# Three-layer embedding interaction network with a dense top, 512 examples

A Trainium2 kernel in raw Bass, and a series of changes to it. Each change is traced through the code, then its result is given.

The kernel handles 512 examples in 16 chunks of 32. For each chunk the Pool queue gathers embedding rows into `gat`, and the sync queue stores them in `x0_rows` and loads them back, spread over partitions, into `x0base`, `spread0` and `spread`. The vector engine multiplies fields with fields, or with `x1` or `x2`, into the eight-slot ring `prod`; for the groups in `SPLIT` the scalar engine makes a float32r `high` part and the remainder goes to `low`, while the tensor engine sums all groups into `z0`, `z1` and `z2`. The scalar engine applies bias and relu into `x1`, `x2`, `r01` and `r2`, the vector engine reduces `r01` and `r2` to logits, and a dense head ends the kernel. Hand-overs are semaphore waits; many of their counts come from `NUMBER`, `DONE`, the split numbers or the chunk number.

## The inputs

The reference program's inputs, by name, type and shape:

~~~text
dense_ctx: float32 [512, 16]
ids: int32 [512, 39]
tbl_0: float32 [12500, 16]
tbl_1: float32 [12500, 16]
tbl_2: float32 [1000, 16]
tbl_3: float32 [1250, 16]
tbl_4: float32 [12500, 16]
tbl_5: float32 [125000, 16]
tbl_6: float32 [1000, 16]
tbl_7: float32 [1250, 16]
tbl_8: float32 [1250, 16]
tbl_9: float32 [1000, 16]
tbl_10: float32 [1250, 16]
tbl_11: float32 [1000, 16]
tbl_12: float32 [12500, 16]
tbl_13: float32 [12500, 16]
tbl_14: float32 [12500, 16]
tbl_15: float32 [1250, 16]
tbl_16: float32 [1000, 16]
tbl_17: float32 [12500, 16]
tbl_18: float32 [1000, 16]
tbl_19: float32 [125000, 16]
tbl_20: float32 [12500, 16]
tbl_21: float32 [1250, 16]
tbl_22: float32 [12500, 16]
tbl_23: float32 [125000, 16]
tbl_24: float32 [125000, 16]
tbl_25: float32 [1250, 16]
tbl_26: float32 [1000, 16]
tbl_27: float32 [1250, 16]
tbl_28: float32 [1000, 16]
tbl_29: float32 [1250, 16]
tbl_30: float32 [125000, 16]
tbl_31: float32 [1250, 16]
tbl_32: float32 [12500, 16]
tbl_33: float32 [125000, 16]
tbl_34: float32 [1000, 16]
tbl_35: float32 [1250, 16]
tbl_36: float32 [125000, 16]
tbl_37: float32 [12500, 16]
tbl_38: float32 [12500, 16]
W_top1: float32 [272, 512]
b_top1: float32 [512]
W_top2: float32 [512, 256]
b_top2: float32 [256]
W_top3: float32 [256, 1]
L0_rec_w0: float32 [39, 39, 128]
L0_rec_w1: float32 [39, 64, 128]
L0_rec_w2: float32 [39, 64, 128]
L0_rec_b0: float32 [128]
L0_rec_b1: float32 [128]
L0_rec_b2: float32 [128]
~~~

## The kernel

This version passes the check below.

~~~python
from contextlib import ExitStack
import numpy as np
import concourse.bass as bass
from concourse import mybir
P = 128
B = 512
F = 39
D = 16
S = 128
HALF = S // 2
DENSE = 16
H1, H2 = 512, 256
CB = 32
N = CB * D
NCH = B // CB
QUAD = 32
FPT = P // QUAD
GAT = -(-F // FPT)
LAST = (F - FPT * (GAT - 1)) * QUAD
GBUF = 3
DELTAS = (F + 1) // 2
DPT = P // F
T0 = -(-DELTAS // DPT)
R0 = DPT * F
R0_LAST = (DPT - (DPT * T0 - DELTAS)) * F
ROWS = F + FPT * (-(-(DELTAS - 1) // FPT))
G0 = -(-T0 // 2)
G1 = GAT
RING = 8
HRING = 4
EARLY = 6
LAST_EARLY = 4
RELU0_AFTER = (2, 2, 4)
PIECES = ((0, 3), (3, 6), (6, 10))
SPLIT = {"L0": (1,), "L2": (1, 3, 6, 8), "L1": (1, 3, 5, 7, 9)}
ON_DVE = {}
FIRST_GATHERS = {("L1", 1): 3, ("L1", 4): 3, ("L1", 7): 4}
GATHERS_AFTER = {("L0", 0): 2, ("L2", 1): 4, ("L1", 2): 2, ("L2", 6): 2}
ALU = mybir.AluOpType
ACT = mybir.ActivationFunctionType
AX = mybir.AxisListType
F32 = mybir.dt.float32
F32R = mybir.dt.float32r
I32 = mybir.dt.int32
def early_of(i):
    return LAST_EARLY if i == NCH - 1 else EARLY
def stages_of(i):
    out = []
    early = early_of(i)
    if i < NCH:
        out.append((i, "L0", range(G0)))
    if i >= 1:
        out.append((i - 1, "L2", range(early)))
    if i < NCH:
        out.append((i, "L1", range(G1)))
    if i >= 1:
        out.append((i - 1, "L2", range(early, G1)))
    return out
def finish_order(kind, gs):
    out = []
    for g in gs:
        if g not in SPLIT[kind]:
            out.append(g)
        if g - 1 in gs and g - 1 in SPLIT[kind]:
            out.append(g - 1)
    if gs[-1] in SPLIT[kind]:
        out.append(gs[-1])
    return out
STAGES = [x for i in range(NCH + 1) for x in stages_of(i)]
ORDER = [(c, kind, g) for c, kind, gs in STAGES for g in gs]
NUMBER = {x: n + 1 for n, x in enumerate(ORDER)}
DONE = {x: n + 1 for n, x in enumerate((c, kind, g) for c, kind, gs in STAGES for g in finish_order(kind, gs))}
SPLITS = [x for x in ORDER if x[2] in SPLIT[x[1]]]
SPLIT_NUMBER = {x: n + 1 for n, x in enumerate(SPLITS)}
POOL_NUMBER = {x: n + 1 for n, x in enumerate(x for x in SPLITS if x[1:] not in ON_DVE)}
DVE_NUMBER = {x: n + 1 for n, x in enumerate(x for x in SPLITS if x[1:] in ON_DVE)}
LOWS_AFTER = {}
for i in range(NCH + 1):
    for c, kind, gs in stages_of(i):
        for g in gs:
            if (c, kind, g) in DVE_NUMBER:
                at = NUMBER[c, kind, g] + ON_DVE[kind, g]
                if i >= NCH - 1:
                    at = min(at, NUMBER[c, kind, gs[-1]])
                LOWS_AFTER.setdefault(at, []).append((c, kind, g))
def slot(c, kind, g):
    return (NUMBER[c, kind, g] - 1) % RING
def split_slot(c, kind, g):
    return (SPLIT_NUMBER[c, kind, g] - 1) % HRING
def shape_of(kind, g):
    if kind == "L0":
        return (R0_LAST, 1) if g == G0 - 1 else (R0, 2)
    return (LAST, 2) if g == G1 - 1 else (P, 2)
def whole(kind):
    return [g for g in range(G1) if g not in SPLIT[kind]]
def gathers_after(i, kind, g):
    return FIRST_GATHERS.get((kind, g), 0) if i == 0 else GATHERS_AFTER.get((kind, g), 0)
def stage_end(c, kind):
    return max(DONE[c, kind, g] for g in range(G0 if kind == "L0" else G1))
def tower_kernel(nc, ids, offsets, table, w0a, w0b, w1, w1_split, w2, w2_split, biases, wt1, bt1, wt2, bt2, wt3, ctxT, out):
    with ExitStack() as ctx:
        def sb(name, shape, dt=F32):
            return ctx.enter_context(nc.sbuf_tensor(name, shape, dt))
        def psum(name, shape, dt=F32):
            return ctx.enter_context(nc.psum_tensor(name, shape, dt))
        def sem(name):
            return ctx.enter_context(nc.semaphore(name))
        ids_sb = sb("ids_sb", [P, NCH, GAT], I32)
        offsets_sb = sb("offsets_sb", [P, GAT], I32)
        index = sb("index", [P, NCH, GAT], I32)
        gat = sb("gat", [P, GBUF, GAT, D])
        x0_dram = nc.dram_tensor("x0_rows", [NCH, ROWS, N], F32, kind="Internal")
        x0base = sb("x0base", [R0, N])
        spread0 = sb("spread0", [P, T0, N])
        spread = sb("spread", [P, 2, G1, N])
        w0_sb = sb("w0_sb", [R0, T0, S])
        w1_sb = sb("w1_sb", [P, 2 * len(whole("L1")), S])
        w2_sb = sb("w2_sb", [P, 2 * len(whole("L2")), S])
        high_w = {k: sb(f"high_w_{k}", [P, 2 * len(SPLIT[k]), S], F32R) for k in SPLIT}
        low_w = {k: sb(f"low_w_{k}", [P, 2 * len(SPLIT[k]), S], F32R) for k in SPLIT}
        wide1, wide2 = 2 * len(SPLIT["L1"]) * S, 2 * len(SPLIT["L2"]) * S
        n1, n2 = -(-wide1 // N), -(-wide2 // N)
        w1_part = spread[:, 1, 0:n1, :].rearrange("p g n -> p (g n)")[:, 0:wide1]
        w2_part = spread[:, 1, n1:n1 + n2, :].rearrange("p g n -> p (g n)")[:, 0:wide2]
        bias_sb = sb("bias_sb", [S, 3])
        prod = sb("prod", [P, RING, 2, N])
        w0_mirror = prod[0:R0, 0, :, :].rearrange("p k n -> p (k n)")[:, 0:T0 * S]
        high = sb("high", [P, HRING, 2, N], F32R)
        low = sb("low", [P, HRING, 2, N], F32R)
        r01 = sb("r01", [P, N])
        r2 = sb("r2", [P, N])
        logit01 = sb("logit01", [P, B])
        logit2 = sb("logit2", [P, B])
        ctx_sb = sb("ctx_sb", [DENSE, B])
        wt1_sb = sb("wt1_sb", [P, 2, H1])
        wt1c_sb = sb("wt1c_sb", [DENSE, H1])
        bt1_sb = sb("bt1_sb", [P, H1 // P])
        wt2_sb = sb("wt2_sb", [P, H1 // P, H2])
        bt2_sb = sb("bt2_sb", [P, H2 // P])
        wt3_sb = sb("wt3_sb", [P, H2 // P])
        y_sb = sb("y_sb", [1, B])
        h1 = spread0[:, 0:H1 // P, :]
        h2 = spread0[:, H1 // P:H1 // P + H2 // P, :]
        base = psum("base", [P, N])
        x1 = psum("x1", [P, 2, N])
        x2 = psum("x2", [P, 2, N])
        z0 = psum("z0", [P, N])
        z1 = psum("z1", [P, N])
        z2 = psum("z2", [P, N])
        h1_sum = (z0, x1[:, 0, :], x1[:, 1, :], base)
        h2_sum = (z1, x2[:, 0, :])
        ids_in = sem("ids_in")
        index_ready = sem("index_ready")
        w0_in = sem("w0_in")
        w1_in = sem("w1_in")
        w2_in = sem("w2_in")
        bias_in = sem("bias_in")
        top_in = sem("top_in")
        gathered = [sem(f"gathered{b}") for b in range(GBUF)]
        x0_stored = [sem(f"x0_stored{b}") for b in range(2)]
        base_in = sem("base_in")
        base_ready = sem("base_ready")
        spread0_first = sem("spread0_first")
        spread0_in = sem("spread0_in")
        spread_in = [[sem(f"spread_in{p}_{b}") for b in range(2)] for p in range(len(PIECES))]
        w0_folded = sem("w0_folded")
        high_w_ready = sem("high_w_ready")
        low_w_ready = sem("low_w_ready")
        prod_done = sem("prod_done")
        high_ready = sem("high_ready")
        pool_low = sem("pool_low")
        dve_low = sem("dve_low")
        mm_done = sem("mm_done")
        x1_ready = sem("x1_ready")
        x2_ready = sem("x2_ready")
        r0_ready = sem("r0_ready")
        r1_ready = sem("r1_ready")
        r2_ready = sem("r2_ready")
        summed01 = sem("summed01")
        summed2 = sem("summed2")
        h1_done = sem("h1_done")
        h1_ready = sem("h1_ready")
        h2_done = sem("h2_done")
        h2_ready = sem("h2_ready")
        y_done = sem("y_done")
        y_ready = sem("y_ready")
        out_written = sem("out_written")
        block = ctx.enter_context(nc.Block())
        @block.sync
        def _(sp):
            def store_x0(c):
                sp.wait_ge(gathered[c % GBUF], 16 * GAT * (c // GBUF + 1))
                done = x0_stored[c % 2]
                first = x0_dram[c, 0:1, 0:1]
                full = GAT - 1
                sp.dma_start(bass.AP(first.tensor, first.offset, [[D, P], [FPT * N, full], [1, D]]),
                             gat[:, c % GBUF, 0:full, :]).then_inc(done, 16)
                tail = x0_dram[c, FPT * full:FPT * full + 1, 0:1]
                sp.dma_start(bass.AP(tail.tensor, tail.offset, [[D, LAST], [1, D]]),
                             gat[0:LAST, c % GBUF, full, :]).then_inc(done, 16)
                again = x0_dram[c, F:F + 1, 0:1]
                many = (ROWS - F) // FPT
                sp.dma_start(bass.AP(again.tensor, again.offset, [[D, P], [FPT * N, many], [1, D]]),
                             gat[:, c % GBUF, 0:many, :]).then_inc(done, 16)
            def load_base(c):
                sp.wait_ge(x0_stored[c % 2], 48 * (c // 2 + 1))
                if c >= 1:
                    sp.wait_ge(base_ready, c)
                row = x0_dram[c, 0:1, 0:1]
                for j in range(DPT):
                    sp.dma_start(x0base[j * F:(j + 1) * F, :], bass.AP(row.tensor, row.offset, [[N, F], [1, N]])
                                 ).then_inc(base_in, 16)
            def load_spread0(c, at, end, done):
                if c >= 1:
                    sp.wait_ge(prod_done, NUMBER[c - 1, "L0", G0 - 1])
                for j in range(DPT):
                    many = min(end, DELTAS - j * T0) - at
                    row = x0_dram[c, j * T0 + at:j * T0 + at + 1, 0:1]
                    src = bass.AP(row.tensor, row.offset, [[N, F], [1, many * N]])
                    sp.dma_start(spread0[j * F:(j + 1) * F, at:at + many, :].rearrange("p t n -> p (t n)"), src
                                 ).then_inc(done, 16)
            def load_spread(c, p):
                at, end = PIECES[p]
                if c == 1 and p == 0:
                    sp.wait_ge(low_w_ready, 3)
                if c >= 2:
                    sp.wait_ge(prod_done, NUMBER[c - 2, "L2", end - 1])
                for q in range(FPT):
                    many = min(end, F - q * G1) - at
                    row = x0_dram[c, q * G1 + at:q * G1 + at + 1, 0:1]
                    src = bass.AP(row.tensor, row.offset, [[0, QUAD], [1, many * N]])
                    sp.dma_start(spread[q * QUAD:(q + 1) * QUAD, c % 2, at:at + many, :].rearrange("p g n -> p (g n)"),
                                 src).then_inc(spread_in[p][c % 2], 16)
            sp.dma_start(ids_sb[:, :, :], ids).then_inc(ids_in, 16)
            sp.dma_start(offsets_sb[:, :], offsets).then_inc(ids_in, 16)
            sp.dma_start(w0_sb[:, :, :], w0a).then_inc(w0_in, 16)
            sp.dma_start(w0_mirror, w0b).then_inc(w0_in, 16)
            sp.dma_start(bias_sb[:, :], biases).then_inc(bias_in, 16)
            sp.dma_start(w1_part, w1_split).then_inc(w1_in, 16)
            sp.dma_start(w2_part, w2_split).then_inc(w2_in, 16)
            sp.dma_start(w1_sb[:, :, :], w1).then_inc(w1_in, 16)
            sp.dma_start(w2_sb[:, :, :], w2).then_inc(w2_in, 16)
            store_x0(0)
            load_base(0)
            load_spread0(0, 0, 2, spread0_first)
            load_spread0(0, 2, T0, spread0_in)
            for p in range(len(PIECES)):
                load_spread(0, p)
            store_x0(1)
            load_base(1)
            load_spread0(1, 0, T0, spread0_in)
            for p in range(len(PIECES)):
                load_spread(1, p)
            sp.dma_start(wt1_sb[:, :, :], wt1[0:2 * P, :].rearrange("(t p) n -> p t n", p=P)).then_inc(top_in, 16)
            sp.dma_start(wt1c_sb[:, :], wt1[2 * P:, :]).then_inc(top_in, 16)
            sp.dma_start(bt1_sb[:, :], bt1).then_inc(top_in, 16)
            sp.dma_start(wt2_sb[:, :, :], wt2.rearrange("(t p) n -> p t n", p=P)).then_inc(top_in, 16)
            sp.dma_start(bt2_sb[:, :], bt2).then_inc(top_in, 16)
            sp.dma_start(wt3_sb[:, :], wt3).then_inc(top_in, 16)
            sp.dma_start(ctx_sb[:, :], ctxT).then_inc(top_in, 16)
            store_x0(2)
            for i in range(1, NCH - 1):
                load_base(i + 1)
                load_spread0(i + 1, 0, T0, spread0_in)
                for p in range(len(PIECES)):
                    load_spread(i + 1, p)
                if i + 2 < NCH:
                    store_x0(i + 2)
            sp.wait_ge(y_ready, 1)
            sp.dma_start(out.rearrange("b o -> o b"), y_sb[:, :]).then_inc(out_written, 16)
            sp.wait_ge(out_written, 16)
        @block.gpsimd
        def _(pool):
            def gather(c, j):
                if j == 0 and c >= GBUF:
                    old = c - GBUF
                    pool.wait_ge(x0_stored[old % 2], 48 * (old // 2 + 1))
                rows = LAST if j == GAT - 1 else P
                pool.indirect_dma_start(
                    out=gat[0:rows, c % GBUF, j, :], out_offset=None, in_=table,
                    in_offset=bass.IndirectOffsetOnAxis(ap=index[0:rows, c, j:j + 1], axis=0),
                ).then_inc(gathered[c % GBUF], 16)
            def take_low(c, kind, g):
                pool.wait_ge(high_ready, SPLIT_NUMBER[c, kind, g])
                rows, k = shape_of(kind, g)
                h = split_slot(c, kind, g)
                pool.tensor_tensor(low[0:rows, h, 0:k, :], prod[0:rows, slot(c, kind, g), 0:k, :],
                                   high[0:rows, h, 0:k, :].bitcast(F32), ALU.subtract).then_inc(pool_low, 1)
            pool.wait_ge(ids_in, 32)
            pool.tensor_tensor(index[:, :, :], ids_sb[:, :, :],
                               offsets_sb[:, :].unsqueeze(1).to_broadcast([P, NCH, GAT]), ALU.add
                               ).then_inc(index_ready, 1)
            pool.wait_ge(index_ready, 1)
            for c in range(2):
                for j in range(GAT):
                    gather(c, j)
            for i in range(NCH + 1):
                ahead = [(i + 2, j) for j in range(GAT)] if i + 2 < NCH else []
                for c, kind, gs in stages_of(i):
                    for g in gs:
                        if (c, kind, g) in POOL_NUMBER:
                            take_low(c, kind, g)
                        for _ in range(gathers_after(i, kind, g)):
                            if ahead:
                                gather(*ahead.pop(0))
                assert not ahead
        @block.scalar
        def _(act):
            def split_weights(kind, rows, w):
                act.activation(high_w[kind][0:rows, :, :].rearrange("p t s -> p (t s)"), w, ACT.Copy
                               ).then_inc(high_w_ready, 1)
            def take_base(c):
                act.wait_ge(base_in, 16 * DPT * (c + 1))
                if c >= 1:
                    act.wait_ge(prod_done, NUMBER[c - 1, "L0", G0 - 1])
                act.activation(base[0:R0, :], x0base[:, :], ACT.Copy).then_inc(base_ready, 1)
            def take_high(c, kind, g):
                n = SPLIT_NUMBER[c, kind, g]
                act.wait_ge(prod_done, NUMBER[c, kind, g])
                if n > HRING:
                    act.wait_ge(mm_done, DONE[SPLITS[n - 1 - HRING]])
                rows, k = shape_of(kind, g)
                act.activation(high[0:rows, split_slot(c, kind, g), 0:k, :],
                               prod[0:rows, slot(c, kind, g), 0:k, :], ACT.Copy).then_inc(high_ready, 1)
            def copies(to, z, layer, tile, ready):
                if tile == 0:
                    parts = [(0, HALF, 0), (HALF, S, 0)]
                else:
                    parts = [(q * QUAD, (q + 1) * QUAD, (q + 1) % 2 * QUAD) for q in range(FPT)]
                for at, end, k in parts:
                    act.activation(to[at:end, tile, :], z[k:k + end - at, :], ACT.Relu,
                                   bias=bias_sb[k:k + end - at, layer:layer + 1]).then_inc(ready, 1)
            def relu0(c, part):
                if part == 0:
                    act.wait_ge(mm_done, stage_end(c, "L0"))
                    if c >= 1:
                        act.wait_ge(prod_done, NUMBER[c - 1, "L1", G1 - 1])
                if part < 2:
                    copies(x1, z0, 0, part, x1_ready)
                    return
                if c >= 1:
                    act.wait_ge(summed01, c)
                act.activation(r01[0:HALF, :], z0[HALF:S, :], ACT.Relu,
                               bias=bias_sb[HALF:S, 0:1]).then_inc(r0_ready, 1)
            def relu1(c, part):
                if part == 0:
                    act.wait_ge(mm_done, stage_end(c, "L1"))
                    if c >= 1:
                        act.wait_ge(prod_done, NUMBER[c - 1, "L2", G1 - 1])
                if part < 2:
                    copies(x2, z1, 1, part, x2_ready)
                    return
                act.activation(r01[HALF:S, :], z1[HALF:S, :], ACT.Relu,
                               bias=bias_sb[HALF:S, 1:2]).then_inc(r1_ready, 1)
            def relu2(c):
                act.wait_ge(mm_done, stage_end(c, "L2"))
                if c >= 1:
                    act.wait_ge(summed2, c)
                act.activation(r2[:, :], z2[:, :], ACT.Relu, bias=bias_sb[:, 2:3]).then_inc(r2_ready, 1)
            act.wait_ge(w0_folded, 1)
            split_weights("L0", R0, w0_sb[:, 2 * SPLIT["L0"][0]:2 * SPLIT["L0"][0] + 2, :].rearrange("p t s -> p (t s)"))
            act.wait_ge(w1_in, 32)
            split_weights("L1", P, w1_part)
            act.wait_ge(w2_in, 32)
            split_weights("L2", P, w2_part)
            act.wait_ge(bias_in, 16)
            take_base(0)
            for i in range(NCH + 1):
                if i >= 1:
                    for part in range(3):
                        relu1(i - 1, part)
                if i == NCH:
                    relu2(NCH - 2)
                for c, kind, gs in stages_of(i):
                    for g in gs:
                        if (c, kind, g) in SPLIT_NUMBER:
                            take_high(c, kind, g)
                        if kind == "L0" and g == G0 - 1 and i >= 2:
                            relu2(i - 2)
                        if kind == "L2" and i < NCH:
                            for part in range(3):
                                if g == RELU0_AFTER[part]:
                                    relu0(i, part)
                        if kind == "L1" and g == 3 and i + 1 < NCH:
                            take_base(i + 1)
                    if kind == "L0" and i == 0:
                        for part in range(3):
                            relu0(i, part)
            relu2(NCH - 1)
            act.wait_ge(top_in, 16 * 7)
            for m in range(H1 // P):
                act.wait_ge(h1_done, m + 1)
                act.activation(h1[:, m, :], h1_sum[m][:, :], ACT.Relu,
                               bias=bt1_sb[:, m:m + 1]).then_inc(h1_ready, 1)
            for m in range(H2 // P):
                act.wait_ge(h2_done, m + 1)
                act.activation(h2[:, m, :], h2_sum[m][:, :], ACT.Relu,
                               bias=bt2_sb[:, m:m + 1]).then_inc(h2_ready, 1)
            act.wait_ge(y_done, 1)
            act.activation(y_sb[:, :], z0[0:1, :], ACT.Copy).then_inc(y_ready, 1)
        @block.vector
        def _(dve):
            def free_slot(c, kind, g):
                n = NUMBER[c, kind, g] - RING
                if n < 1:
                    return
                old = ORDER[n - 1]
                if old in DVE_NUMBER:
                    dve.wait_ge(dve_low, DVE_NUMBER[old])
                elif old in POOL_NUMBER:
                    dve.wait_ge(pool_low, POOL_NUMBER[old])
                else:
                    dve.wait_ge(mm_done, DONE[old])
            def product0(c, g):
                if g == 0:
                    dve.wait_ge(base_ready, c + 1)
                    if c == 0:
                        dve.wait_ge(spread0_first, 16 * DPT)
                    else:
                        dve.wait_ge(spread0_in, 16 * DPT * (c + 1))
                if c == 0 and g == 1:
                    dve.wait_ge(spread0_in, 16 * DPT)
                free_slot(c, "L0", g)
                rows, k = shape_of("L0", g)
                dve.tensor_tensor(prod[0:rows, slot(c, "L0", g), 0:k, :], spread0[0:rows, 2 * g:2 * g + k, :],
                                  base[0:rows, :].unsqueeze(1).to_broadcast([rows, k, N]),
                                  ALU.mult).then_inc(prod_done, 1)
            def product(c, kind, g):
                x, ready = (x1, x1_ready) if kind == "L1" else (x2, x2_ready)
                if g == 0:
                    dve.wait_ge(ready, (2 + FPT) * (c + 1))
                for p, (at, _) in enumerate(PIECES):
                    if g == at and kind == "L1":
                        dve.wait_ge(spread_in[p][c % 2], 16 * FPT * (c // 2 + 1))
                free_slot(c, kind, g)
                rows, k = shape_of(kind, g)
                dve.tensor_tensor(prod[0:rows, slot(c, kind, g), :, :],
                                  spread[0:rows, c % 2, g, :].unsqueeze(1).to_broadcast([rows, k, N]),
                                  x[0:rows, :, :], ALU.mult).then_inc(prod_done, 1)
            def sum01(c):
                dve.wait_ge(r0_ready, c + 1)
                dve.wait_ge(r1_ready, c + 1)
                dve.tensor_reduce(logit01[:, c * CB:(c + 1) * CB], r01[:, :].rearrange("p (b d) -> p b d", d=D),
                                  AX.X, ALU.add).then_inc(summed01, 1)
            def sum2(c):
                dve.wait_ge(r2_ready, c + 1)
                dve.tensor_reduce(logit2[:, c * CB:(c + 1) * CB], r2[:, :].rearrange("p (b d) -> p b d", d=D),
                                  AX.X, ALU.add).then_inc(summed2, 1)
            def take_low(c, kind, g):
                dve.wait_ge(high_ready, SPLIT_NUMBER[c, kind, g])
                rows, k = shape_of(kind, g)
                h = split_slot(c, kind, g)
                dve.tensor_tensor(low[0:rows, h, 0:k, :], prod[0:rows, slot(c, kind, g), 0:k, :],
                                  high[0:rows, h, 0:k, :].bitcast(F32), ALU.subtract).then_inc(dve_low, 1)
            def split_weights(kind, rows, w, done):
                dve.wait_ge(high_w_ready, done)
                dve.tensor_tensor(low_w[kind][0:rows, :, :].rearrange("p t s -> p (t s)"), w,
                                  high_w[kind][0:rows, :, :].rearrange("p t s -> p (t s)").bitcast(F32),
                                  ALU.subtract).then_inc(low_w_ready, 1)
            dve.wait_ge(w0_in, 32)
            w0_all = w0_sb[:, :, :].rearrange("p t s -> p (t s)")
            dve.tensor_tensor(w0_all, w0_all, w0_mirror, ALU.add).then_inc(w0_folded, 1)
            split_weights("L0", R0, w0_sb[:, 2 * SPLIT["L0"][0]:2 * SPLIT["L0"][0] + 2, :].rearrange("p t s -> p (t s)"), 1)
            split_weights("L1", P, w1_part, 2)
            split_weights("L2", P, w2_part, 3)
            for i in range(NCH + 1):
                for c, kind, gs in stages_of(i):
                    for g in gs:
                        if kind == "L0":
                            product0(c, g)
                        else:
                            product(c, kind, g)
                        for x in LOWS_AFTER.get(NUMBER[c, kind, g], ()):
                            take_low(*x)
                        if kind == "L2" and g == 1:
                            sum01(c)
                        if kind == "L2" and g == 3 and c >= 1:
                            sum2(c - 1)
            sum2(NCH - 1)
        @block.tensor
        def _(pe):
            def sum_whole(c, kind, g, closes):
                z, w = {"L0": (z0, w0_sb), "L1": (z1, w1_sb), "L2": (z2, w2_sb)}[kind]
                at = 2 * g if kind == "L0" else 2 * whole(kind).index(g)
                rows, k = shape_of(kind, g)
                pe.wait_ge(prod_done, NUMBER[c, kind, g])
                for j in range(k):
                    last = pe.matmul(z[:, :], w[0:rows, at + j, :], prod[0:rows, slot(c, kind, g), j, :],
                                     start=g == 0 and j == 0, stop=closes and j == k - 1)
                last.then_inc(mm_done, 1)
            def sum_high(c, kind, g):
                z = {"L0": z0, "L1": z1, "L2": z2}[kind]
                at = 2 * SPLIT[kind].index(g)
                rows, k = shape_of(kind, g)
                h = split_slot(c, kind, g)
                pe.wait_ge(high_ready, SPLIT_NUMBER[c, kind, g])
                for j in range(k):
                    for v in (high_w, low_w):
                        pe.matmul(z[:, :], v[kind][0:rows, at + j, :], high[0:rows, h, j, :],
                                  start=g == 0 and j == 0 and v is high_w, stop=False)
            def sum_low(c, kind, g, closes):
                z = {"L0": z0, "L1": z1, "L2": z2}[kind]
                at = 2 * SPLIT[kind].index(g)
                rows, k = shape_of(kind, g)
                h = split_slot(c, kind, g)
                if (c, kind, g) in POOL_NUMBER:
                    pe.wait_ge(pool_low, POOL_NUMBER[c, kind, g])
                else:
                    pe.wait_ge(dve_low, DVE_NUMBER[c, kind, g])
                for j in range(k):
                    last = pe.matmul(z[:, :], high_w[kind][0:rows, at + j, :], low[0:rows, h, j, :],
                                     start=False, stop=closes and j == k - 1)
                last.then_inc(mm_done, 1)
            def sum_stage(c, kind, gs):
                closing = stage_end(c, kind)
                if gs[0] == 0 and c >= 1:
                    pe.wait_ge({"L0": r0_ready, "L1": r1_ready, "L2": r2_ready}[kind], c)
                for g in gs:
                    if g in SPLIT[kind]:
                        sum_high(c, kind, g)
                    else:
                        sum_whole(c, kind, g, DONE[c, kind, g] == closing)
                    if g - 1 in gs and g - 1 in SPLIT[kind]:
                        sum_low(c, kind, g - 1, DONE[c, kind, g - 1] == closing)
                if gs[-1] in SPLIT[kind]:
                    sum_low(c, kind, gs[-1], DONE[c, kind, gs[-1]] == closing)
            pe.wait_ge(w1_in, 32)
            pe.wait_ge(w2_in, 32)
            pe.wait_ge(low_w_ready, 3)
            for i in range(NCH):
                for c, kind, gs in stages_of(i):
                    sum_stage(c, kind, gs)
            pe.wait_ge(top_in, 16 * 7)
            pe.wait_ge(r0_ready, NCH)
            for m in range(H1 // P):
                pe.matmul(h1_sum[m][:, :], wt1c_sb[:, m * P:(m + 1) * P], ctx_sb[:, :], start=True, stop=False)
            for c, kind, gs in stages_of(NCH):
                sum_stage(c, kind, gs)
            pe.wait_ge(summed01, NCH)
            for m in range(H1 // P):
                pe.matmul(h1_sum[m][:, :], wt1_sb[:, 0, m * P:(m + 1) * P], logit01[:, :], start=False, stop=False)
            pe.wait_ge(summed2, NCH)
            for m in range(H1 // P):
                pe.matmul(h1_sum[m][:, :], wt1_sb[:, 1, m * P:(m + 1) * P], logit2[:, :],
                          start=False, stop=True).then_inc(h1_done, 1)
            for m in range(H2 // P):
                for k in range(H1 // P):
                    if m == 0:
                        pe.wait_ge(h1_ready, k + 1)
                    last = pe.matmul(h2_sum[m][:, :], wt2_sb[:, k, m * P:(m + 1) * P], h1[:, k, :],
                                     start=(k == 0), stop=(k == H1 // P - 1))
                last.then_inc(h2_done, 1)
            for k in range(H2 // P):
                pe.wait_ge(h2_ready, k + 1)
                last = pe.matmul(z0[0:1, :], wt3_sb[:, k:k + 1], h2[:, k, :],
                                 start=(k == 0), stop=(k == H2 // P - 1))
            last.then_inc(y_done, 1)
def layer_rows(w, gs):
    full = np.zeros((FPT * G1, 2, QUAD, S), w.dtype)
    full[:F] = w.reshape(F, 2, QUAD, S)
    full = full.reshape(FPT, G1, 2, QUAD, S)
    rows = np.stack([np.stack([full[q, :, (q + tile) % 2] for q in range(FPT)]) for tile in range(2)])
    return rows.transpose(1, 3, 2, 0, 4)[:, :, list(gs)].reshape(P, 2 * len(gs) * S)
def first_rows(w, second, first):
    full = np.zeros((T0 * DPT, F, S), w.dtype)
    full[:DELTAS] = w[first, second]
    return full.reshape(DPT, T0, F, S).transpose(0, 2, 1, 3).reshape(R0, T0 * S)
def kernel(**inputs):
    import concourse.bacc as bacc
    from concourse.bass_utils import run_bass_kernel_spmd
    a = {k: np.asarray(v) for k, v in inputs.items()}
    fields = np.arange(F)
    h_of = np.tile(fields, (DELTAS, 1))
    k_of = np.stack([(fields + d) % F for d in range(DELTAS)])
    w0 = a["L0_rec_w0"]
    w0b = first_rows(w0, h_of, k_of).reshape(DPT, F, T0, S).copy()
    w0b[0, :, 0, :] = 0
    starts = np.cumsum([0] + [a[f"tbl_{f}"].shape[0] for f in range(F)])[:F]
    ids = np.zeros((NCH, CB, GAT * FPT), np.int32)
    ids[:, :, :F] = a["ids"].reshape(NCH, CB, F)
    offsets = np.zeros(GAT * FPT, np.int32)
    offsets[:F] = starts
    arrays = {
        "ids": ids.reshape(NCH, CB, GAT, FPT).transpose(3, 1, 0, 2).reshape(P, NCH * GAT),
        "offsets": np.repeat(offsets.reshape(GAT, FPT).T, QUAD, axis=0),
        "table": np.concatenate([a[f"tbl_{f}"] for f in range(F)], axis=0),
        "w0a": first_rows(w0, k_of, h_of),
        "w0b": w0b.reshape(R0, T0 * S),
        "w1": layer_rows(a["L0_rec_w1"], whole("L1")),
        "w1_split": layer_rows(a["L0_rec_w1"], SPLIT["L1"]),
        "w2": layer_rows(a["L0_rec_w2"], whole("L2")),
        "w2_split": layer_rows(a["L0_rec_w2"], SPLIT["L2"]),
        "biases": np.stack([a["L0_rec_b0"], a["L0_rec_b1"], a["L0_rec_b2"]], axis=1),
        "wt1": a["W_top1"],
        "bt1": a["b_top1"].reshape(-1, P).T,
        "wt2": a["W_top2"],
        "bt2": a["b_top2"].reshape(-1, P).T,
        "wt3": a["W_top3"].reshape(-1, P).T,
        "ctxT": a["dense_ctx"].T,
    }
    arrays = {f"{k}_dram": np.ascontiguousarray(v) for k, v in arrays.items()}
    nc = bacc.Bacc("TRN2", target_bir_lowering=False, num_devices=1)
    ap = {k: nc.dram_tensor(k, v.shape, mybir.dt.from_np(v.dtype), kind="ExternalInput").ap()
          for k, v in arrays.items()}
    out = nc.dram_tensor("out_dram", (B, 1), F32, kind="ExternalOutput").ap()
    tower_kernel(nc, *[ap[f"{k}_dram"] for k in ("ids", "offsets", "table", "w0a", "w0b", "w1", "w1_split", "w2",
                                                 "w2_split", "biases",
                                                 "wt1", "bt1", "wt2", "bt2", "wt3", "ctxT")], out)
    r = run_bass_kernel_spmd(nc, [arrays], core_ids=[0])
    return r.results[0]["out_dram"]
~~~

## The check

Each version is built for the chip and then run in the instruction-level simulator with its race detector on. The run must end, and the outputs must be finite and agree with the reference within bounds. A version can fail by a data race (a PSUM bank conflict among them), a semaphore race, a deadlock, NaN or inf, wrong values, a read of memory that it has not written, or a refusal by the build. The simulator fills memory that was never written with NaN and refuses most reads of bytes that still belong to an earlier tile.

## Change 1, to the kernel above

~~~diff
--- before.py
+++ after.py
@@ -32,10 +32,10 @@
 LAST_EARLY = 4
 RELU0_AFTER = (2, 2, 4)
 PIECES = ((0, 3), (3, 6), (6, 10))
-SPLIT = {"L0": (1,), "L2": (1, 3, 6, 8), "L1": (1, 3, 5, 7, 9)}
-ON_DVE = {}
+SPLIT = {"L0": (1,), "L2": (0, 1, 2, 5, 6, 9), "L1": (1, 2, 4, 5, 7, 9)}
+ON_DVE = {("L2", 1): 3, ("L2", 2): 3, ("L1", 5): 4, ("L2", 9): 4}
 FIRST_GATHERS = {("L1", 1): 3, ("L1", 4): 3, ("L1", 7): 4}
-GATHERS_AFTER = {("L0", 0): 2, ("L2", 1): 4, ("L1", 2): 2, ("L2", 6): 2}
+GATHERS_AFTER = {("L0", 0): 3, ("L2", 1): 5, ("L1", 2): 1, ("L2", 6): 1}
 ALU = mybir.AluOpType
 ACT = mybir.ActivationFunctionType
 AX = mybir.AxisListType
@@ -118,10 +118,9 @@
         w2_sb = sb("w2_sb", [P, 2 * len(whole("L2")), S])
         high_w = {k: sb(f"high_w_{k}", [P, 2 * len(SPLIT[k]), S], F32R) for k in SPLIT}
         low_w = {k: sb(f"low_w_{k}", [P, 2 * len(SPLIT[k]), S], F32R) for k in SPLIT}
-        wide1, wide2 = 2 * len(SPLIT["L1"]) * S, 2 * len(SPLIT["L2"]) * S
-        n1, n2 = -(-wide1 // N), -(-wide2 // N)
-        w1_part = spread[:, 1, 0:n1, :].rearrange("p g n -> p (g n)")[:, 0:wide1]
-        w2_part = spread[:, 1, n1:n1 + n2, :].rearrange("p g n -> p (g n)")[:, 0:wide2]
+        n1, n2 = 2 * len(SPLIT["L1"]) * S // N, -(-2 * len(SPLIT["L2"]) * S // N)
+        w1_part = spread[:, 1, 0:n1, :].rearrange("p g n -> p (g n)")
+        w2_part = spread[:, 1, n1:n1 + n2, :].rearrange("p g n -> p (g n)")[:, 0:2 * len(SPLIT["L2"]) * S]
         bias_sb = sb("bias_sb", [S, 3])
         prod = sb("prod", [P, RING, 2, N])
         w0_mirror = prod[0:R0, 0, :, :].rearrange("p k n -> p (k n)")[:, 0:T0 * S]
@@ -406,8 +405,8 @@
                     return
                 old = ORDER[n - 1]
                 if old in DVE_NUMBER:
-                    dve.wait_ge(dve_low, DVE_NUMBER[old])
-                elif old in POOL_NUMBER:
+                    return
+                if old in POOL_NUMBER:
                     dve.wait_ge(pool_low, POOL_NUMBER[old])
                 else:
                     dve.wait_ge(mm_done, DONE[old])
~~~

The change splits more groups of L1 and L2, gives four of the `low` subtractions to the vector engine, moves gathers, rewrites the `w1_part` and `w2_part` views, and has `free_slot` return without a wait for groups in `DVE_NUMBER`. Two things are to be checked: whether every `prod` slot is read by `take_low` before its next product overwrites it, and whether the waits on `high_ready`, `dve_low` and `mm_done` can all be met.

`prod` has `RING = 8` slots, so product n overwrites product n−8. Chunk 0's L0 takes numbers 1 to 4 and its L1 takes 5 to 14. `("L1", 5)` is number 10, in slot 1, and its delay of 4 puts `take_low` after product 14. Product 18, chunk 1's L0 group 3, is the next writer of slot 1, and `free_slot` returns for it. Products 15, 16 and 17 wait for `pool_low` 3, `mm_done` 7 and `pool_low` 4, while the matmuls that use this subtraction end at `mm_done` 11. The subtraction's own `high_ready` wait reaches back to product 10. No wait covers its read of `prod`, so the write is unordered against it.

The waits can all be met: products n+1 to n+4 free slots of groups n−7 to n−4, whose subtractions are queued by product n.

On a chip the vector queue is strict FIFO (the Trainium skill, PSUM page) and three products lie between, so harm to the data is not expected; the race detector still demands a semaphore, and the write to `prod` is a data race.

Verdict: it fails with a data race.

Result: the version failed with a data race.

~~~text
RaceCondition: Single-core race (core 0)
WRITE(prod) without proper synchronization with prior op READ(prod) which is DVE instruction #19, but this WRITE is only synchronized with DVE instructions through #14.
Prior Instruction I-2378 : DVE TensorTensor wait:S[high_ready]>=5 out=[dt.float32r@low_set:[[4096, 128], [1, 1024]]] in=[dt.float32@prod_set+1024:[[8192, 128], [1, 1024]], dt.float32@high_set:[[4096, 128], [1, 1024]]] op=AluOpType.subtract  update:S[dve_low]++1
Current Instruction I-2387 : DVE TensorTensor out=[dt.float32@prod_set+1024:[[8192, 78], [1, 512]]] in=[dt.float32@spread0_set+3072:[[3584, 78], [1, 512]], dt.float32@base_set:[[512, 78], [1, 512]]] op=AluOpType.mult  update:S[prod_done]++1
~~~

## Change 2, to the kernel above

~~~diff
--- before.py
+++ after.py
@@ -437,6 +437,13 @@
                 dve.tensor_tensor(prod[0:rows, slot(c, kind, g), :, :],
                                   spread[0:rows, c % 2, g, :].unsqueeze(1).to_broadcast([rows, k, N]),
                                   x[0:rows, :, :], ALU.mult).then_inc(prod_done, 1)
+            def first_copies():
+                dve.wait_ge(bias_in, 16)
+                dve.wait_ge(mm_done, stage_end(0, "L0"))
+                for q in range(FPT):
+                    k = (q + 1) % 2 * QUAD
+                    dve.tensor_scalar(x1[q * QUAD:(q + 1) * QUAD, 1, :], z0[k:k + QUAD, :],
+                                      bias_sb[k:k + QUAD, 0:1], 0.0, ALU.add, ALU.max).then_inc(x1_ready, 1)
             def sum01(c):
                 dve.wait_ge(r0_ready, c + 1)
                 dve.wait_ge(r1_ready, c + 1)
@@ -476,6 +483,8 @@
                             sum01(c)
                         if kind == "L2" and g == 3 and c >= 1:
                             sum2(c - 1)
+                    if i == 0 and kind == "L0":
+                        first_copies()
             sum2(NCH - 1)
         @block.tensor
         def _(pe):
~~~

The change adds `first_copies` to the vector block, which writes `x1[:, 1, :]` from `z0` with bias and relu and raises `x1_ready`, and calls it after the first L0 stage. Two things are to be checked: whether `x1_ready` reaches `(2 + FPT) * (c + 1)` only when chunk `c`'s copies are all written, and whether accesses to `x1` and `z0` by the scalar and vector engines are ordered.

For chunk 0, `relu0` raises `x1_ready` twice in part 0 and four times in part 1, six in all. `first_copies` raises it four times more, so chunk 0 gives ten. `product` waits for 6, and for chunk 1 it waits for 12, which ten plus chunk 1's two part-0 copies already satisfy. The count no longer means that all copies are written, and two engines now write chunk 0's `x1[:, 1, :]`.

Those faults come later than one in `z0`. Both `act.wait_ge(mm_done, stage_end(c, "L0"))` and `dve.wait_ge(mm_done, stage_end(0, "L0"))` wait for 4. Then the scalar engine's first copy reads `z0[0:64, :]`, while the vector engine reads `z0[32:64, :]` and `z0[0:32, :]` in turn. `mm_done` orders the scalar engine only after the fourth product, and no semaphore lies between the two sets of reads.

`z0` holds 512 fp32 per partition, one bank. The Trainium skill's PSUM page states that ScalarE and VectorE reads of one bank and quadrant collide. This is the scalar engine's first instruction after the wait, ahead of any part-1 write, and it can do harm on a chip too.

Verdict: it fails with a data race.

Result: the version failed with a data race.

~~~text
PsumBankConflict: PSUM bank conflict (core 0): Activation READ(z0) and the earlier DVE READ(z0) both use PSUM bank 5, partitions 0-31, and nothing orders them: the earlier instruction is DVE instruction #12 and engine Activation is only synchronized with DVE instructions through #8. Two engines may not access one 2048-byte PSUM bank within the same 32-partition quadrant at the same time, reads included and whether or not their bytes overlap (here partitions 0-31 on DVE and 0-63 on Activation): the bank is one single-ported RAM per partition and the hardware does not arbitrate. On trn2 the NEFF runs to completion and NRT reports TRAINIUM_NC_ERROR_TYPE_PSUM_COLLISION (NRT_EXEC_COMPLETED_WITH_ERR, code 1004), a colliding read can return corrupted data and a colliding Activation or DVE write is mostly dropped; measured for every pairing of a PE write, an Activation read or write and a DVE read or write in one block, clean across quadrants and across banks. Order the two with a semaphore wait, or put them on different banks. (neuron-cc's scheduler fences such pairs, in a pass concourse does not run; Tile serializes the accesses to each PSUM bank.)
[cut]
~~~

## Change 3, to the kernel above

This one passes the check and is taken as given; a later change starts from it.

~~~diff
--- before.py
+++ after.py
@@ -32,10 +32,10 @@
 LAST_EARLY = 4
 RELU0_AFTER = (2, 2, 4)
 PIECES = ((0, 3), (3, 6), (6, 10))
-SPLIT = {"L0": (1,), "L2": (1, 3, 6, 8), "L1": (1, 3, 5, 7, 9)}
-ON_DVE = {}
+SPLIT = {"L0": (1,), "L2": (0, 1, 2, 5, 6, 9), "L1": (1, 2, 4, 5, 7, 9)}
+ON_DVE = {("L2", 1): 3, ("L2", 2): 3, ("L1", 5): 4, ("L2", 9): 4}
 FIRST_GATHERS = {("L1", 1): 3, ("L1", 4): 3, ("L1", 7): 4}
-GATHERS_AFTER = {("L0", 0): 2, ("L2", 1): 4, ("L1", 2): 2, ("L2", 6): 2}
+GATHERS_AFTER = {("L0", 0): 3, ("L2", 1): 5, ("L1", 2): 1, ("L2", 6): 1}
 ALU = mybir.AluOpType
 ACT = mybir.ActivationFunctionType
 AX = mybir.AxisListType
~~~

## Change 4, to the kernel above

This one passes the check and is taken as given; a later change starts from it.

~~~diff
--- before.py
+++ after.py
@@ -219,13 +219,13 @@
                     src = bass.AP(row.tensor, row.offset, [[N, F], [1, many * N]])
                     sp.dma_start(spread0[j * F:(j + 1) * F, at:at + many, :].rearrange("p t n -> p (t n)"), src
                                  ).then_inc(done, 16)
-            def load_spread(c, p):
+            def load_spread(c, p, qs=range(FPT)):
                 at, end = PIECES[p]
                 if c == 1 and p == 0:
                     sp.wait_ge(low_w_ready, 3)
                 if c >= 2:
                     sp.wait_ge(prod_done, NUMBER[c - 2, "L2", end - 1])
-                for q in range(FPT):
+                for q in qs:
                     many = min(end, F - q * G1) - at
                     row = x0_dram[c, q * G1 + at:q * G1 + at + 1, 0:1]
                     src = bass.AP(row.tensor, row.offset, [[0, QUAD], [1, many * N]])
~~~

## Change 5, to the kernel above

~~~diff
--- before.py
+++ after.py
@@ -34,7 +34,8 @@
 PIECES = ((0, 3), (3, 6), (6, 10))
 SPLIT = {"L0": (1,), "L2": (1, 3, 6, 8), "L1": (1, 3, 5, 7, 9)}
 ON_DVE = {}
-FIRST_GATHERS = {("L1", 1): 3, ("L1", 4): 3, ("L1", 7): 4}
+FIRST_GATHERS = {("L0", 1): 7, ("L1", 9): 3}
+FIRST_CUTS = ((0, 2), (2, 4), (4, T0))
 GATHERS_AFTER = {("L0", 0): 2, ("L2", 1): 4, ("L1", 2): 2, ("L2", 6): 2}
 ALU = mybir.AluOpType
 ACT = mybir.ActivationFunctionType
~~~

The change moves the gathers issued in the first iteration to seven after L0 group 1 and three after L1 group 9, and defines a constant `FIRST_CUTS`. Two things are to be checked: whether `ahead` is emptied in every iteration with each gather issued once, and whether the new order lets `gathered[2]`, which `store_x0(2)` waits for, and `pool_low` reach their counts without a circular wait.

In iteration 0, `ahead` holds the ten gathers of chunk 2. `gathers_after` returns 7 at L0 group 1 and 3 at L1 group 9, and 0 at every other group, so ten are popped. From iteration 1 `GATHERS_AFTER` gives 2 + 4 + 2 + 2 = 10, and from iteration 14 the list starts empty behind `if ahead:`. Each gather is issued once and the assertion holds. `FIRST_CUTS` is a constant with no reader.

Chunk 2 is below `GBUF = 3`, so its gathers carry no wait of their own; the last three stand behind `take_low(0, "L1", 9)`, which needs `high_ready` 6. That `take_high` needs product 14 and the matmuls of `("L1", 1)`; product 14 needs `pool_low` 2. All of it feeds on chunk 0's loads. `take_base(1)`, between these `take_high` calls, needs `load_base(1)`, which the sync queue issues before `store_x0(2)`.

So nothing ahead of the last gathers depends on `gathered[2]`. Ten increments of 16 bring it to the 160 that `store_x0(2)` awaits, and `pool_low` rises in its old order. No circular wait exists.

Verdict: it passes the check.

Result: the version passed the check.

## Change 6, on top of change 3

This one passes the check and is taken as given; a later change starts from it.

~~~diff
--- before.py
+++ after.py
@@ -118,10 +118,9 @@
         w2_sb = sb("w2_sb", [P, 2 * len(whole("L2")), S])
         high_w = {k: sb(f"high_w_{k}", [P, 2 * len(SPLIT[k]), S], F32R) for k in SPLIT}
         low_w = {k: sb(f"low_w_{k}", [P, 2 * len(SPLIT[k]), S], F32R) for k in SPLIT}
-        wide1, wide2 = 2 * len(SPLIT["L1"]) * S, 2 * len(SPLIT["L2"]) * S
-        n1, n2 = -(-wide1 // N), -(-wide2 // N)
-        w1_part = spread[:, 1, 0:n1, :].rearrange("p g n -> p (g n)")[:, 0:wide1]
-        w2_part = spread[:, 1, n1:n1 + n2, :].rearrange("p g n -> p (g n)")[:, 0:wide2]
+        n1, n2 = 2 * len(SPLIT["L1"]) * S // N, -(-2 * len(SPLIT["L2"]) * S // N)
+        w1_part = spread[:, 1, 0:n1, :].rearrange("p g n -> p (g n)")
+        w2_part = spread[:, 1, n1:n1 + n2, :].rearrange("p g n -> p (g n)")[:, 0:2 * len(SPLIT["L2"]) * S]
         bias_sb = sb("bias_sb", [S, 3])
         prod = sb("prod", [P, RING, 2, N])
         w0_mirror = prod[0:R0, 0, :, :].rearrange("p k n -> p (k n)")[:, 0:T0 * S]
~~~

## Change 7, on top of change 4

~~~diff
--- before.py
+++ after.py
@@ -34,7 +34,8 @@
 PIECES = ((0, 3), (3, 6), (6, 10))
 SPLIT = {"L0": (1,), "L2": (1, 3, 6, 8), "L1": (1, 3, 5, 7, 9)}
 ON_DVE = {}
-FIRST_GATHERS = {("L1", 1): 3, ("L1", 4): 3, ("L1", 7): 4}
+FIRST_GATHERS = {("L0", 1): 7, ("L1", 9): 3}
+FIRST_CUTS = ((0, 2), (2, 4), (4, T0))
 GATHERS_AFTER = {("L0", 0): 2, ("L2", 1): 4, ("L1", 2): 2, ("L2", 6): 2}
 ALU = mybir.AluOpType
 ACT = mybir.ActivationFunctionType
@@ -160,7 +161,7 @@
         x0_stored = [sem(f"x0_stored{b}") for b in range(2)]
         base_in = sem("base_in")
         base_ready = sem("base_ready")
-        spread0_first = sem("spread0_first")
+        spread0_first = [sem(f"spread0_first{n}") for n in range(len(FIRST_CUTS))]
         spread0_in = sem("spread0_in")
         spread_in = [[sem(f"spread_in{p}_{b}") for b in range(2)] for p in range(len(PIECES))]
         w0_folded = sem("w0_folded")
@@ -202,18 +203,18 @@
                 many = (ROWS - F) // FPT
                 sp.dma_start(bass.AP(again.tensor, again.offset, [[D, P], [FPT * N, many], [1, D]]),
                              gat[:, c % GBUF, 0:many, :]).then_inc(done, 16)
-            def load_base(c):
+            def load_base(c, js=range(DPT)):
                 sp.wait_ge(x0_stored[c % 2], 48 * (c // 2 + 1))
                 if c >= 1:
                     sp.wait_ge(base_ready, c)
                 row = x0_dram[c, 0:1, 0:1]
-                for j in range(DPT):
+                for j in js:
                     sp.dma_start(x0base[j * F:(j + 1) * F, :], bass.AP(row.tensor, row.offset, [[N, F], [1, N]])
                                  ).then_inc(base_in, 16)
-            def load_spread0(c, at, end, done):
+            def load_spread0(c, at, end, done, js=range(DPT)):
                 if c >= 1:
                     sp.wait_ge(prod_done, NUMBER[c - 1, "L0", G0 - 1])
-                for j in range(DPT):
+                for j in js:
                     many = min(end, DELTAS - j * T0) - at
                     row = x0_dram[c, j * T0 + at:j * T0 + at + 1, 0:1]
                     src = bass.AP(row.tensor, row.offset, [[N, F], [1, many * N]])
@@ -241,11 +242,11 @@
             sp.dma_start(w1_sb[:, :, :], w1).then_inc(w1_in, 16)
             sp.dma_start(w2_sb[:, :, :], w2).then_inc(w2_in, 16)
             store_x0(0)
-            load_base(0)
-            load_spread0(0, 0, 2, spread0_first)
-            load_spread0(0, 2, T0, spread0_in)
+            load_base(0, (0, 1))
+            for n, (at, end) in enumerate(FIRST_CUTS):
+                load_spread0(0, at, end, spread0_first[n], (0, 1))
             for p in range(len(PIECES)):
-                load_spread(0, p)
+                load_spread(0, p, (0, 1))
             store_x0(1)
             load_base(1)
             load_spread0(1, 0, T0, spread0_in)
@@ -309,6 +310,26 @@
             def split_weights(kind, rows, w):
                 act.activation(high_w[kind][0:rows, :, :].rearrange("p t s -> p (t s)"), w, ACT.Copy
                                ).then_inc(high_w_ready, 1)
+            def load_first():
+                act.wait_ge(x0_stored[0], 48)
+                j = DPT - 1
+                row = x0_dram[0, 0:1, 0:1]
+                act.dma_start(x0base[j * F:(j + 1) * F, :], bass.AP(row.tensor, row.offset, [[N, F], [1, N]])
+                              ).then_inc(base_in, 16)
+                for n, (at, end) in enumerate(FIRST_CUTS):
+                    many = min(end, DELTAS - j * T0) - at
+                    row = x0_dram[0, j * T0 + at:j * T0 + at + 1, 0:1]
+                    src = bass.AP(row.tensor, row.offset, [[N, F], [1, many * N]])
+                    act.dma_start(spread0[j * F:(j + 1) * F, at:at + many, :].rearrange("p t n -> p (t n)"), src
+                                  ).then_inc(spread0_first[n], 16)
+            def load_first_spread():
+                for p, (at, end) in enumerate(PIECES):
+                    for q in (2, 3):
+                        many = min(end, F - q * G1) - at
+                        row = x0_dram[0, q * G1 + at:q * G1 + at + 1, 0:1]
+                        src = bass.AP(row.tensor, row.offset, [[0, QUAD], [1, many * N]])
+                        act.dma_start(spread[q * QUAD:(q + 1) * QUAD, 0, at:at + many, :].rearrange("p g n -> p (g n)"),
+                                      src).then_inc(spread_in[p][0], 16)
             def take_base(c):
                 act.wait_ge(base_in, 16 * DPT * (c + 1))
                 if c >= 1:
@@ -364,9 +385,11 @@
             act.wait_ge(w2_in, 32)
             split_weights("L2", P, w2_part)
             act.wait_ge(bias_in, 16)
+            load_first()
             take_base(0)
+            load_first_spread()
             for i in range(NCH + 1):
-                if i >= 1:
+                if i >= 2:
                     for part in range(3):
                         relu1(i - 1, part)
                 if i == NCH:
@@ -375,6 +398,9 @@
                     for g in gs:
                         if (c, kind, g) in SPLIT_NUMBER:
                             take_high(c, kind, g)
+                        if i == 1 and kind == "L0" and g == 1:
+                            for part in range(3):
+                                relu1(0, part)
                         if kind == "L0" and g == G0 - 1 and i >= 2:
                             relu2(i - 2)
                         if kind == "L2" and i < NCH:
@@ -414,12 +440,11 @@
             def product0(c, g):
                 if g == 0:
                     dve.wait_ge(base_ready, c + 1)
-                    if c == 0:
-                        dve.wait_ge(spread0_first, 16 * DPT)
-                    else:
-                        dve.wait_ge(spread0_in, 16 * DPT * (c + 1))
-                if c == 0 and g == 1:
-                    dve.wait_ge(spread0_in, 16 * DPT)
+                    if c >= 1:
+                        dve.wait_ge(spread0_in, 16 * DPT * c)
+                for n, (at, _) in enumerate(FIRST_CUTS):
+                    if c == 0 and 2 * g == at:
+                        dve.wait_ge(spread0_first[n], 16 * DPT)
                 free_slot(c, "L0", g)
                 rows, k = shape_of("L0", g)
                 dve.tensor_tensor(prod[0:rows, slot(c, "L0", g), 0:k, :], spread0[0:rows, 2 * g:2 * g + k, :],
~~~

The change moves part of the first chunk's loads to the scalar queue, loads `spread0` in three cuts with a semaphore each, regroups the first gathers, and moves the first `relu1` calls after L0 group 1. Two things are to be checked: whether the `base_in`, `spread0_first`, `spread0_in` and `spread_in` counts match the loads issued, and whether the scalar engine's new order leaves every wait satisfiable.

For chunk 0 the sync queue issues `js` 0 and 1 and the scalar queue issues `j = DPT - 1 = 2`: `base_in` gets 32 + 16 = 48, and each `spread0_first[n]` gets 32 + 16 = 48, as awaited. The cuts start at 0, 2 and 4, where groups 0, 1 and 2 wait; group 3 reads within the cut (4, 7) already awaited. `spread_in[p][0]` gets 32 + 32 = 64 = `16 * FPT`. `spread0_in` starts with chunk 1, and the wait is now `16 * DPT * c`, 48 for it. All counts match.

`load_first` waits for `x0_stored[0]` at 48, which `store_x0(0)` raises with no need of the scalar engine. `load_first_spread` adds no wait and fills only `spread[64:128, 0]`, apart from the weights in `spread[:, 1]`.

`relu1(0)` now follows `take_high(1, "L0", 1)`. That needs the matmuls of `("L1", 3)` and product 16, whose inputs are `base_ready` 2, chunk 1's `spread0` and slots freed by chunk 0's L1 groups 2 and 3; none needs `x2`. The first reader, L2 group 0, is product 19. `relu1` runs once per chunk, and the regrouped gathers still sum to ten without waits of their own, so every wait can be met.

Verdict: it passes the check.

Result: the version passed the check.

## Change 8, on top of change 6

~~~diff
--- before.py
+++ after.py
@@ -23,7 +23,7 @@
 T0 = -(-DELTAS // DPT)
 R0 = DPT * F
 R0_LAST = (DPT - (DPT * T0 - DELTAS)) * F
-ROWS = F + FPT * (-(-(DELTAS - 1) // FPT))
+ROWS = F + DELTAS - 1
 G0 = -(-T0 // 2)
 G1 = GAT
 RING = 8
@@ -75,14 +75,8 @@
 POOL_NUMBER = {x: n + 1 for n, x in enumerate(x for x in SPLITS if x[1:] not in ON_DVE)}
 DVE_NUMBER = {x: n + 1 for n, x in enumerate(x for x in SPLITS if x[1:] in ON_DVE)}
 LOWS_AFTER = {}
-for i in range(NCH + 1):
-    for c, kind, gs in stages_of(i):
-        for g in gs:
-            if (c, kind, g) in DVE_NUMBER:
-                at = NUMBER[c, kind, g] + ON_DVE[kind, g]
-                if i >= NCH - 1:
-                    at = min(at, NUMBER[c, kind, gs[-1]])
-                LOWS_AFTER.setdefault(at, []).append((c, kind, g))
+for x in DVE_NUMBER:
+    LOWS_AFTER.setdefault(min(NUMBER[x] + ON_DVE[x[1:]], len(ORDER)), []).append(x)
 def slot(c, kind, g):
     return (NUMBER[c, kind, g] - 1) % RING
 def split_slot(c, kind, g):
@@ -405,8 +399,8 @@
                     return
                 old = ORDER[n - 1]
                 if old in DVE_NUMBER:
-                    dve.wait_ge(dve_low, DVE_NUMBER[old])
-                elif old in POOL_NUMBER:
+                    return
+                if old in POOL_NUMBER:
                     dve.wait_ge(pool_low, POOL_NUMBER[old])
                 else:
                     dve.wait_ge(mm_done, DONE[old])
~~~

The change sets `ROWS` to `F + DELTAS - 1`, builds `LOWS_AFTER` without the stage limit in the last iterations, and has `free_slot` return without a wait for groups in `DVE_NUMBER`. Two things are to be checked: whether `store_x0` writes every row of `x0_dram` that the loads read, and whether each vector `take_low` comes early enough for its `prod` slot and for waits on `dve_low`.

`ROWS` is now 39 + 19 = 58. In `store_x0` the first two DMAs write rows 0 to 38. The third has `many = (ROWS - F) // FPT` = 19 // 4 = 4, so it writes 4 · 4 = 16 rows, 39 to 54. Rows 55, 56 and 57 of `x0_dram` are written by no DMA. `load_spread0(0, 2, T0, spread0_in)` at j = 2 has `many` = min(7, 20 − 14) − 2 = 4 and starts at row 14 + 2 = 16. Field h reads rows 16 + h to 19 + h, so fields 36, 37 and 38 reach rows 55, 56 and 57. They load unwritten memory, which the simulator holds as NaN, into products that the L0 matmuls sum.

For the vector subtractions the longest delay is 4 products against a slot reuse of 8, so each read is issued before the overwrite. But `free_slot` returns without a `dve_low` wait, so product 18 overwrites the slot of product 10 unordered against its `take_low`: a second fault.

It comes later, because product 2 already waits on `spread0_in` for that load. The read of `x0_rows` delivers the NaN first.

Verdict: it produces NaN or inf.

Result: the version produced NaN or inf.

~~~text
NonfiniteError: x0_rows has 3072 nan elements, 3.8461538461538463%
~~~

## Change 9, on top of change 7

~~~diff
--- before.py
+++ after.py
@@ -310,26 +310,6 @@
             def split_weights(kind, rows, w):
                 act.activation(high_w[kind][0:rows, :, :].rearrange("p t s -> p (t s)"), w, ACT.Copy
                                ).then_inc(high_w_ready, 1)
-            def load_first():
-                act.wait_ge(x0_stored[0], 48)
-                j = DPT - 1
-                row = x0_dram[0, 0:1, 0:1]
-                act.dma_start(x0base[j * F:(j + 1) * F, :], bass.AP(row.tensor, row.offset, [[N, F], [1, N]])
-                              ).then_inc(base_in, 16)
-                for n, (at, end) in enumerate(FIRST_CUTS):
-                    many = min(end, DELTAS - j * T0) - at
-                    row = x0_dram[0, j * T0 + at:j * T0 + at + 1, 0:1]
-                    src = bass.AP(row.tensor, row.offset, [[N, F], [1, many * N]])
-                    act.dma_start(spread0[j * F:(j + 1) * F, at:at + many, :].rearrange("p t n -> p (t n)"), src
-                                  ).then_inc(spread0_first[n], 16)
-            def load_first_spread():
-                for p, (at, end) in enumerate(PIECES):
-                    for q in (2, 3):
-                        many = min(end, F - q * G1) - at
-                        row = x0_dram[0, q * G1 + at:q * G1 + at + 1, 0:1]
-                        src = bass.AP(row.tensor, row.offset, [[0, QUAD], [1, many * N]])
-                        act.dma_start(spread[q * QUAD:(q + 1) * QUAD, 0, at:at + many, :].rearrange("p g n -> p (g n)"),
-                                      src).then_inc(spread_in[p][0], 16)
             def take_base(c):
                 act.wait_ge(base_in, 16 * DPT * (c + 1))
                 if c >= 1:
@@ -385,11 +365,9 @@
             act.wait_ge(w2_in, 32)
             split_weights("L2", P, w2_part)
             act.wait_ge(bias_in, 16)
-            load_first()
             take_base(0)
-            load_first_spread()
             for i in range(NCH + 1):
-                if i >= 2:
+                if i >= 1:
                     for part in range(3):
                         relu1(i - 1, part)
                 if i == NCH:
~~~

The change removes `load_first` and `load_first_spread` with their calls from the scalar block, and starts the `relu1` calls at the top of the loop from iteration 1. Two things are to be checked: whether `base_in`, `spread0_first` and `spread_in` still reach the counts waited for in the first chunk, and whether `relu1` runs once per chunk, so that `x2_ready` and `r1_ready` count correctly.

The sync block keeps `load_base(0, (0, 1))`, two DMAs that raise `base_in` to 32. The third strip, j = 2, came from `load_first` in the version it starts from, and is now issued by neither queue. `take_base(0)` waits for `16 * DPT * (c + 1)` = 48. `spread0_first[n]` likewise stops at 32 of 48, and `spread_in[p][0]` at 32 of 64.

The next increments of `base_in` are in `load_base(1)`, which before its DMAs executes `sp.wait_ge(base_ready, c)` for 1. `base_ready` is raised by `take_base`, which is parked on `base_in`. That closes the circle: scalar waits for sync, and sync waits for scalar. The vector engine waits for `base_ready` 1 in `product0(0, 0)`, and the tensor engine for `prod_done` 1.

`relu1` holds a second fault. The top of iteration 1 now calls `relu1(0, part)`, and the call under `if i == 1 and kind == "L0" and g == 1:` remains, so chunk 0 would raise `x2_ready` by 12 and `r1_ready` by 2. The scalar engine never gets there, because `take_base(0)` stands before its loop. The kernel deadlocks on `base_in`.

Verdict: it deadlocks.

Result: the version deadlocked.

~~~text
DeadlockException: Deadlock detected!
simulate(): machine quiescent with 52 timeline(s) still parked — deadlock:
  core 0 I-1336: parked on SemWait { wait: SyncWait { sync_type: semaphore, id: 112, ant_name: Some("base_in"), wait_mode: sem_ge_imm, wait_value: Some(48), wait_reg: None }, receive_overhead_ns: 8 }
  core 0 I-1338: parked on DeviceAcquire { device: Engine { engine: Activation, component: WAIT_STAGE }, role: OTHER, parts: DeviceParts { mask: 65535, mode: 0 } }
  core 0 I-1340: parked on DeviceAcquire { device: Engine { engine: Activation, component: WAIT_STAGE }, role: OTHER, parts: DeviceParts { mask: 65535, mode: 0 } }
  core 0 I-1341: parked on DeviceAcquire { device: Engine { engine: Activation, component: WAIT_STAGE }, role: OTHER, parts: DeviceParts { mask: 65535, mode: 0 } }
[cut]
~~~
